# A change to a kernel

A Trainium2 kernel in raw Bass. Each change is traced through the code before it is run; then its result is given, and at the end why.

## The inputs

From the reference program:

~~~python
kernel_name = 'mk_vit_tower_postln_d1_tok_img1024_r4_6b3ebd'
~~~

The reference program's inputs, by name, type and shape:

~~~text
x: float32 [16, 3, 96, 96]
L0_tok_W_lin: float32 [256, 768]
L0_tok_b_lin: float32 [256]
L0_tok_class_token: float32 [1, 1, 256]
L0_tok_position_embeddings: float32 [1, 37, 256]
L0_attn_Wq: float32 [256, 1024]
L0_attn_Wk: float32 [256, 1024]
L0_attn_Wv: float32 [256, 512]
L0_attn_Wa: float32 [256, 8]
L0_attn_Wb: float32 [256, 8]
L0_attn_Wg: float32 [256, 512]
L0_attn_Wo: float32 [512, 256]
L0_attn_A_log: float32 [8]
L0_attn_dt_bias: float32 [8]
L0_attn_conv_q: float32 [1024, 4]
L0_attn_conv_k: float32 [1024, 4]
L0_attn_conv_v: float32 [512, 4]
L0_attn_o_norm_w: float32 [64]
L0_ffn_weight_q: int8 [256, 256]
L0_ffn_weight_scale: float32 [256]
L0_ffn_bias: float32 [256]
~~~

## The kernel

This version passes the check below. Parts that the changes do not touch are left out, as marked.

~~~python
from contextlib import ExitStack
import numpy as np
import concourse.bass as bass
from concourse import mybir
F32 = mybir.dt.float32
BF16 = mybir.dt.bfloat16
I8 = mybir.dt.int8
I32 = mybir.dt.int32
ALU = mybir.AluOpType
ACT = mybir.ActivationFunctionType
AX = mybir.AxisListType
P = 128
NSEQ, T = 16, 37
NCP = NSEQ // 2
SEAT = 64
NTOK = NSEQ * T
HSEQ = NSEQ // 2
HTOK = HSEQ * T
D = 256
DC = D // P
NF = 6
NPATCH = T - 1
HPATCH = HSEQ * NPATCH
H, KD, VD = 8, 128, 64
NPAIR = H // 2
NCH = 2 * H
KS = 4
ROWS = SEAT + T
XW = 2 * T
DROWS = 48
BETA_ROW = 32
EPS_NORM2 = 1e-12
EPS_RMS = 1e-5
EPS_LN = 1e-5
EPS_Q = 1e-6
EULER = float(np.e)
MAGIC = 12582912.0
WARM = 8
CUTS = (0, 8, 18, 28, T)
FIRST_STEP = T - 1
OUT_ROWS = ((28, T), (18, 28), (8, 18), (4, 8), (0, 4))
NDRAM = 3
NOUT = len(OUT_ROWS)
PIECES = ((0, 512), (512, NTOK))
FIRST_PIECES = ((0, HTOK), (HTOK, 512), (512, NTOK))
N_FIRST = 13 + NOUT
N_ZEROED = N_FIRST + 3
NT = 5
TAIL = NTOK - (NT - 1) * P
GROUPS = ((0, 1), (2, 3), (4,))
NG = len(GROUPS)
LN_STEPS = tuple(2 * len(g) + 1 for g in GROUPS)
Q_STEPS = tuple(len(g) + 2 for g in GROUPS)
def rows_of(n):
    return P if n < NT - 1 else TAIL
def group_of(n):
    return n // 2
def vit_layer(nc, xT, wlin, wq, wk, wv, wg, wab, wo, pos, vecs, taps, adt, onw, idn, wffn, fvec, out):
    with ExitStack() as ctx:
        def sb(name, shape, dt=F32):
            return ctx.enter_context(nc.sbuf_tensor(name, shape, dt))
        def bank2(name):
            return ctx.enter_context(nc.psum_tensor(name, [P, 2, 512], F32))
        def sem(name):
            return ctx.enter_context(nc.semaphore(name))
        def scratch(name, shape):
            return nc.dram_tensor(name, shape, F32, kind="Internal").ap()
        z_rows = scratch("z_rows", (BETA_ROW + H, NTOK))
        e_rows = scratch("e_rows", (H, 2, NCP, DROWS, XW))
        w_rows = [scratch(f"w_rows{j}", (2, hi - lo, SEAT, T)) for j, (lo, hi) in enumerate(OUT_ROWS[:NDRAM])]
        x_sb = sb("x_sb", [P, 2, NF, HPATCH])
        wlin_sb = sb("wlin_sb", [P, NF, D])
        ident = sb("ident", [P, P])
        pos_sb = sb("pos_sb", [P, DC, T])
        vec_sb = sb("vec_sb", [P, 2, DC])
        tap_sb = sb("tap_sb", [P, NPAIR * 5 * KS])
        wab_sb = sb("wab_sb", [P, DC, BETA_ROW + H])
        adt_sb = sb("adt_sb", [P, 2])
        onw_sb = sb("onw_sb", [P, 1])
        wkq_sb = sb("wkq_sb", [P, 2, NPAIR, DC, 2 * KD])
        wv_sb = sb("wv_sb", [P, NPAIR, DC, 2 * VD])
        wg_sb = sb("wg_sb", [P, NPAIR, DC, 2 * VD])
        wo_sb = sb("wo_sb", [P, NPAIR, D])
        wf8 = sb("wf8", [P, DC * D // 4], I32)
        wf = sb("wf", [P, DC, D], BF16)
        fv_sb = sb("fv_sb", [P, 2, D])
        idb16 = sb("idb16", [P, P], BF16)
        hT = sb("hT", [P, DC, NTOK])
        clsp = sb("clsp", [P, DC])
        posb = sb("posb", [P, DC, NPATCH])
        conv = [sb(f"conv{j}", [P, NTOK]) for j in range(3)]
        KQ = sb("KQ", [P, H, NSEQ, 2, T])
        squares = sb("squares", [P, H, NTOK])
        qsq = [squares[:, j, :] for j in range(H)]
        e_sb = [sb(f"e_sb{j}", [P, NCP * XW]) for j in range(3)]
        z_sb = sb("z_sb", [BETA_ROW + H, NTOK])
        za, zb, zabs, ztanh, btanh, zpos, alpha_pos, alpha_neg, alpha_row, beta = [
            sb(n, [P, T]) for n in ("za", "zb", "zabs", "ztanh", "btanh", "zpos", "alpha_pos", "alpha_neg", "alpha_row", "beta")]
        expA = sb("expA", [P, 1])
        euler = sb("euler", [P, 1])
        silu_warm = sb("silu_warm", [P, 1])
        diag = sb("diag", [P, T * T])
        dec = sb("dec", [P, T * T])
        X = sb("X", [P, T, 2, T])
        n2c, rk2, cs, nk, rn = [sb(n, [P, T]) for n in ("n2c", "rk2", "cs", "nk", "rn")]
        tmp = sb("tmp", [P, 19 * 18])
        Ls = sb("Ls", [P, T, T])
        half_c = sb("half_c", [P, 1])
        Wout = [sb(f"Wout{j}", [P, hi - lo, T]) for j, (lo, hi) in enumerate(OUT_ROWS)]
        Wt = sb("Wt", [ROWS, NCP, H, T])
        xv = [sb(f"xv{j}", [P, NTOK]) for j in range(2)]
        vdiag = sb("vdiag", [P, NPAIR * KS, P])
        vT = [sb(f"vT{j}", [P, NSEQ * SEAT]) for j in range(2)]
        Vt = wkq_sb[:, :, :, :, :].rearrange("p a b c d -> p (a b c d)").rearrange("p (q n c) -> p q n c", q=NPAIR, c=P)
        ones = sb("ones", [P, VD])
        blk = sb("blk", [P, P])
        nqe = x_sb[:, :, :, :].rearrange("p a f n -> p (a f n)")[:, 0:NPAIR * NTOK].rearrange("p (q t) -> p q t", t=NTOK)
        gateT = sb("gateT", [P, NPAIR, NTOK])
        norm_tiles = squares[:, NPAIR:2 * NPAIR, :].rearrange("p q (x t) -> p (q x) t", x=2)
        osq = [norm_tiles[:, j, :] for j in range(2)]
        rs_o = [norm_tiles[:, 2 + j, :] for j in range(6)]
        OT = squares[:, 0:NPAIR, :]
        mq_bias = sb("mq_bias", [P, 1])
        q_bias = sb("q_bias", [P, 1])
        mhalf_c = sb("mhalf_c", [P, 4])
        kq_flat = KQ[:, :, :, :, :].rearrange("p h n x t -> p (h n x t)")
        def tiles_in(j):
            return kq_flat[:, j * NT * D:(j + 1) * NT * D].rearrange("p (n d) -> p n d", d=D)
        h1, h1b, hr, f2, x2, res = [tiles_in(j) for j in range(6)]
        alpha = wlin_sb[:, :, :].rearrange("p j d -> p (j d)")[:, 0:T * T].rearrange("p (s t) -> p s t", t=T)
        wlin_flat = wlin_sb[:, :, :].rearrange("p j d -> p (j d)").bitcast(BF16)
        hq = wlin_flat[:, 0:NT * D].rearrange("p (n d) -> p n d", d=D)
        hqT = wlin_flat[:, NT * D:2 * NT * D].rearrange("p (n c t) -> p n c t", c=DC, t=P)
        st1 = sb("st1", [P, NT, 6])
        mv1 = sb("mv1", [P, NT, 2])
        rs1 = sb("rs1", [P, NT])
        amax = sb("amax", [P, NT])
        qs = sb("qs", [P, NT])
        rqs = sb("rqs", [P, NT])
        st2 = sb("st2", [P, NT, 6])
        mv2 = sb("mv2", [P, NT, 2])
        ve = sb("ve", [P, 2, NT])
        rs2 = sb("rs2", [P, NT])
        nm1 = sb("nm1", [P, NT])
        nmr = sb("nmr", [P, NT])
        warm = sb("warm", [P, 512], BF16)
        PB = [bank2(f"PB{j}") for j in range(3)]
        SC = bank2("SC")
        def flat(j):
            return PB[j][:, :, :].rearrange("p a b -> p (a b)")[:, 0:NTOK]
        BANK = [PB[j][:, x, :] for j in range(3) for x in range(2)] + [SC[:, 0, :]]
        PX = [BANK[n // 2][0:rows_of(n), n % 2 * D:n % 2 * D + D] for n in range(NT)]
        PF = PX
        PO = BANK[3:7]
        PSS = SC[:, 1, 0:HTOK]
        PQT = [PO[group_of(n)].bitcast(BF16)[:, (n % 2) * DC * P:(n % 2 + 1) * DC * P].rearrange("p (c t) -> p c t", c=DC)[:, :, 0:rows_of(n)]
               for n in range(NT)]
        small_loaded = sem("small_loaded")
        patch_loaded = [sem(f"patch_loaded{j}") for j in range(NF)]
        late_patch_loaded = [sem(f"late_patch_loaded{j}") for j in range(NF)]
        wk_loaded = [sem(f"wk_loaded{p}") for p in range(NPAIR)]
        wq_loaded = [sem(f"wq_loaded{p}") for p in range(NPAIR)]
        ident_loaded = sem("ident_loaded")
        wv_loaded = sem("wv_loaded")
        wg_loaded = sem("wg_loaded")
        tail_loaded = sem("tail_loaded")
        zeroed = sem("zeroed")
        warm_zeroed = sem("warm_zeroed")
        patch_done = sem("patch_done")
        h_step = sem("h_step")
        z_done = sem("z_done")
# ... lines 172 to 213 left out
        ss_done = sem("ss_done")
        ssn_made = sem("ssn_made")
        rsl_made = sem("rsl_made")
        rs_made = sem("rs_made")
        og_made = sem("og_made")
        ot_made = sem("ot_made")
        wo_ready = sem("wo_ready")
        ffn_weights_made = sem("ffn_weights_made")
# ... lines 222 to 242 left out
        def by_parity(x):
            return x.rearrange("p (n s t) -> p s n t", s=2, t=T)
        W_READS = 16 * 2 * NDRAM
        W_DIRECT = 16 * 2 * sum(hi - lo for lo, hi in OUT_ROWS[NDRAM:])
        block = ctx.enter_context(nc.Block())
        def steps_before(s):
            return 2 * (FIRST_STEP - s)
        def e_store(q, h, par):
            return q.dma_start(e_rows[h, par].rearrange("n s c -> s n c"),
                               e_sb[h % 3][par * SEAT:par * SEAT + DROWS, :].rearrange("s (n c) -> s n c", c=XW))
        def x_read(q, h):
            return q.dma_start(X[h:P:H, :, :, :].rearrange("p s x t -> p (s x t)"),
                               e_rows[h].rearrange("x n s c -> (x n) (s c)")[:, 0:T * XW])
        def w_store(q, j, par):
            return q.dma_start(w_rows[j][par].rearrange("s p t -> p s t"), Wout[j][par * SEAT:(par + 1) * SEAT, :, :])
        def w_read(q, j, par):
            lo, hi = OUT_ROWS[j]
            return q.dma_start(Wt[par * SEAT + lo:par * SEAT + hi, :, :, :].rearrange("s n h t -> s (n h t)"),
                               w_rows[j][par].rearrange("s p t -> s (p t)"))
        def w_row(q, j, par, s):
            to = par * SEAT + s
            return q.dma_start(Wt[to:to + 1, :, :, :].rearrange("s n h t -> s (n h t)"),
                               Wout[j][par * SEAT:(par + 1) * SEAT, s - OUT_ROWS[j][0], :])
# ... lines 266 to 302 left out
            def rows_back(j):
                sp.wait_ge(w_stored[j], 32)
                for par in range(2):
                    w_read(sp, j, par).then_inc(w_early, 16)
            def rows_direct(j):
                sp.wait_ge(wout_made[j], 1)
                for s in range(*OUT_ROWS[j]):
                    w_row(sp, j, 0, s).then_inc(w_last, 16)
# ... lines 311 to 327 left out
        def _(gp):
            gp.memset(diag[:, :], 0.0).then_inc(zeroed, 1)
            for j in range(2):
                gp.memset(vT[j][:, :].rearrange("p (n s) -> p n s", s=SEAT)[:, :, T:], 0.0).then_inc(zeroed, 1)
            gp.memset(ones[:, :], 1.0).then_inc(zeroed, 1)
            gp.memset(blk[:, :], 0.0).then_inc(zeroed, 1)
            for j in range(NOUT):
                gp.memset(Wout[j][:, :, :], 0.0).then_inc(zeroed, 1)
            gp.memset(mq_bias[:, :], -EPS_NORM2 * EPS_RMS).then_inc(zeroed, 1)
            gp.memset(q_bias[:, :], EPS_NORM2 * EPS_RMS).then_inc(zeroed, 1)
            gp.memset(mhalf_c[:, :], -0.5).then_inc(zeroed, 1)
            gp.memset(half_c[:, :], 0.5).then_inc(zeroed, 1)
# ... lines 340 to 348 left out
            def tap_diagonals():
                gp.wait_ge(ident_loaded, 16)
                gp.wait_ge(small_loaded, 16 * 5)
                for p in range(NPAIR):
                    for d in range(KS):
                        i = (p * 5 + 4) * KS + KS - 1 - d
                        gp.tensor_scalar(vdiag[:, p * KS + d, :], ident[:, :], tap_sb[:, i:i + 1], None, ALU.mult).then_inc(vdiag_made, 1)
            def square_q(h):
                gp.wait_ge(silu_done, 2 * h + 2)
                q = KQ[:, h, :, 1, :]
                gp.tensor_tensor(qsq[h].rearrange("p (n t) -> p n t", t=T), q, q, ALU.mult).then_inc(qsq_made, 1)
            def out_weights():
                gp.wait_ge(tail_loaded, 16 * 4)
                gp.tensor_scalar(wo_sb[:, :, :], wo_sb[:, :, :], onw_sb[:, 0:1], None, ALU.mult).then_inc(wo_ready, 1)
            def ffn_weights():
                gp.tensor_copy(wf[:, :, :].rearrange("p c n -> p (c n)"), wf8[:, :].bitcast(I8)).then_inc(ffn_weights_made, 1)
                gp.wait_ge(ident_loaded, 16)
                gp.tensor_copy(idb16[:, :], ident[:, :]).then_inc(ffn_weights_made, 1)
            def decays():
                gp.wait_ge(small_loaded, 16 * 5)
                gp.tensor_tensor(expA[:, :], euler[:, :], adt_sb[:, 0:1], ALU.pow).then_inc(adt_exp, 1)
                gp.wait_ge(alpha_act, 2)
                gp.tensor_scalar(ztanh[:, :], ztanh[:, :], 0.5, 0.5, ALU.mult, ALU.add).then_inc(alpha_pool, 1)
                gp.wait_ge(alpha_pool, 1)
                gp.wait_ge(adt_exp, 1)
                gp.tensor_tensor(alpha_neg[:, :], ztanh[:, :], expA[:, :].broadcast_to([P, T]), ALU.pow).then_inc(alpha_pool, 1)
                gp.wait_ge(zpos_made, 1)
                gp.tensor_tensor(alpha_pos[:, :], euler[:, :].broadcast_to([P, T]), zpos[:, :], ALU.pow).then_inc(alpha_pool, 1)
                gp.wait_ge(alpha_pool, 3)
                gp.tensor_tensor(alpha_row[:, :], alpha_neg[:, :], alpha_pos[:, :], ALU.mult).then_inc(alpha_pool, 1)
            def row_norm():
                gp.wait_ge(solve_pre, 3)
                gp.tensor_tensor(nk[:, :], n2c[:, :], half_c[:, :].broadcast_to([P, T]), ALU.pow).then_inc(nk_made, 1)
                gp.wait_ge(nk_made, 1)
                gp.tensor_tensor(rn[:, :], cs[:, :], nk[:, :], ALU.mult).then_inc(rn_made, 1)
            def row_out(j):
                lo, hi = OUT_ROWS[j]
                t0 = max(c for c in CUTS if c <= lo)
                gp.wait_ge(rn_made, 1)
                gp.wait_ge(zeroed, N_ZEROED)
                gp.wait_ge(solve_step, steps_before(lo))
                gp.tensor_tensor(Wout[j][:, :, t0:], X[:, lo:hi, 1, t0:], rn[:, lo:hi].unsqueeze(2).broadcast_to([P, hi - lo, T - t0]),
                                 ALU.mult).then_inc(wout_made[j], 1)
            gp.wait_ge(zeroed, N_ZEROED)
            gp.wait_ge(patch_done, 2 * DC)
# ... lines 394 to 403 left out
            def deviation(g, norm):
                step, rs, made = ((ln1_step, rs1, rs1_made), (ln2_step, rs2, rs2_made))[norm]
                t = slice(GROUPS[g][0], GROUPS[g][-1] + 1)
                gp.wait_ge(step[g], LN_STEPS[g])
                gp.tensor_tensor(rs[:, t], ve[:, norm, t], mhalf_c[:, 0:len(GROUPS[g])], ALU.pow).then_inc(made, 1)
            def with_bias(n):
                gp.wait_ge(h1_made, n + 1)
                r = rows_of(n)
                gp.tensor_tensor(h1b[0:r, n, :], h1[0:r, n, :], fv_sb[0:r, 1, :], ALU.add).then_inc(h1b_made, 1)
            def residual(n):
                gp.wait_ge(scaled_made, n + 1)
                gp.wait_ge(h1b_made, n + 1)
                gp.tensor_tensor(x2[:, n, :], f2[:, n, :], h1b[:, n, :], ALU.add).then_inc(x2_made[0], 1)
            deviation(0, 0)
            with_bias(0)
# ... lines 419 to 430 left out
        def _(act):
# ... lines 432 to 436 left out
            def bank_of(c):
                return flat((c + 2) % 3)
            def tap0(c):
                act.wait_ge(proj_done, c + 1)
                if c > 2:
                    act.wait_ge(silu_done, c - 2)
                i = ((c // 4) * 5 + c % 4) * KS + KS - 1
                act.activation(conv[c % 3][:, :], bank_of(c), ACT.Copy,
                               scale=tap_sb[:, i:i + 1]).then_inc(conv0_made, 1)
            def silu(c):
                act.wait_ge(tapped, 3 * c + 3)
                act.activation(KQ[:, c // 2, :, c % 2, :], conv[c % 3][:, :].rearrange("p (n t) -> p n t", t=T), ACT.Silu).then_inc(silu_done, 1)
            def copy_e(h):
                act.wait_ge(scores_done, h + 1)
                if h > 2:
                    act.wait_ge(e_stored[(h - 3) % 2], 32 * ((h - 3) // 2 + 1))
                act.activation(e_sb[h % 3][:, :].rearrange("p (b c) -> p b c", b=2), SC[:, :, 0:NCP * XW // 2], ACT.Copy).then_inc(e_copied, 1)
            def unit_bank(u):
                return flat(u % 3)
            def copy_xv(p):
                act.wait_ge(unit_done, p + 1)
                if p > 1:
                    act.wait_ge(vconv_done, p - 1)
                act.activation(xv[p % 2][:, :], unit_bank(p), ACT.Copy).then_inc(xv_copied, 1)
            def silu_v(p):
                act.wait_ge(vconv_done, p + 1)
                if p > 1:
                    act.wait_ge(vtrans_done, p - 1)
                act.activation(vT[p % 2][:, :].rearrange("p (b n s) -> p b n s", b=2, s=SEAT)[:, :, :, 0:T],
                               PB[p % 3][:, :, 0:HTOK].rearrange("p b (n t) -> p b n t", t=T), ACT.Silu).then_inc(v_silu, 1)
            def scaled_l(first, last):
                for s in range(first, last - 1, -1):
                    if s == FIRST_STEP:
                        act.wait_ge(solve_pre, 3)
                    if s + 1 in CUTS[1:]:
                        act.wait_ge(decayed, len(CUTS) - CUTS.index(s + 1))
                    act.activation(Ls[:, s, 0:s], X[:, 0:s, 0, s], ACT.Copy, scale=cs[:, s:s + 1]).then_inc(l_scaled, 1)
            def copy_vt(p):
                act.wait_ge(vtrans_done, p + 1)
                act.activation(Vt[0:ROWS, p, :, :].rearrange("p (b n) c -> p b (n c)", b=2), SC[0:ROWS, :, :], ACT.Copy).then_inc(v_copied, 1)
            def gate(p, u):
                act.wait_ge(unit_done, u + 1)
                act.activation(gateT[:, p, :], unit_bank(u), ACT.Silu).then_inc(unit_taken, 1)
            def q_floor(p, u):
                act.wait_ge(unit_done, u + 1)
                act.activation(nqe[:, p, :], unit_bank(u), ACT.Relu, bias=mq_bias[:, 0:1],
                               scale=EPS_RMS).then_inc(unit_taken, 1)
            act.wait_ge(small_loaded, 16 * 5)
            act.activation(silu_warm[:, :], adt_sb[:, 0:1], ACT.Silu)
            tap0(0)
            act.wait_ge(z_done, 1)
            act.activation(z_sb[:, :].rearrange("p (a n) -> p a n", a=2), SC[0:BETA_ROW + H, :, 0:HTOK], ACT.Copy).then_inc(z_copied, 1)
            tap0(1)
            silu(0)
# ... lines 491 to 495 left out
            act.wait_ge(z_loaded, 16 * 4)
            act.activation(zabs[:, :], za[:, :], ACT.Abs, bias=adt_sb[:, 1:2]).then_inc(zabs_made, 1)
            act.activation(btanh[:, :], zb[:, :], ACT.Tanh, scale=0.5).then_inc(alpha_act, 1)
            act.wait_ge(zabs_made, 1)
            act.activation(ztanh[:, :], zabs[:, :], ACT.Tanh, scale=0.5).then_inc(alpha_act, 1)
            silu(3)
            copy_e(0)
# ... lines 503 to 515 left out
            silu(9)
            copy_e(3)
            tap0(11)
            silu(10)
            tap0(12)
            silu(11)
            copy_e(4)
            tap0(13)
            silu(12)
            copy_e(5)
            tap0(14)
            silu(13)
            tap0(15)
            act.wait_ge(alpha_pool, 4)
            act.wait_ge(alpha_zeroed, 1)
            act.activation(alpha[:, :, 1:], alpha_row[:, 1:].unsqueeze(1).broadcast_to([P, T, T - 1]), ACT.Copy).then_inc(alpha_spread, 1)
            silu(14)
            copy_e(6)
            silu(15)
            copy_xv(0)
            copy_e(7)
            act.wait_ge(e_copied, H)
            e_store(act, H - 1, 1).then_inc(late_e_stored, 16)
            copy_xv(1)
            silu_v(0)
            copy_xv(2)
            scaled_l(FIRST_STEP, 29)
            silu_v(1)
            copy_vt(0)
            copy_xv(3)
            scaled_l(28, 20)
            silu_v(2)
            copy_vt(1)
            silu_v(3)
            copy_vt(2)
            scaled_l(19, 1)
            copy_vt(3)
            for p in range(NPAIR):
                gate(p, 4 + p)
            for p in range(NPAIR):
                q_floor(p, 8 + p)
            def square_o(i):
                act.wait_ge(o_done, i + 1)
                if i > 1:
                    act.wait_ge(ss_done, i - 1)
                for s in range(2):
                    act.activation(by_parity(osq[i % 2])[:, s], PO[(2 * i + s) % 4][:, 0:HTOK // 2].rearrange("p (n t) -> p n t", t=T),
                                   ACT.Square).then_inc(osq_made, 1)
            def log_ss(i):
                act.wait_ge(ssn_made, i + 1)
                act.activation(rs_o[i % 6], rs_o[i % 6], ACT.Ln, bias=q_bias[:, 0:1]).then_inc(rsl_made, 1)
            def inverse_root(i):
                act.wait_ge(rsl_made, i + 1)
                act.activation(rs_o[i % 6], rs_o[i % 6], ACT.Exp, scale=-0.5).then_inc(rs_made, 1)
            def norm1(n):
                act.wait_ge(nm1_made, group_of(n) + 1)
                r = rows_of(n)
                act.activation(h1[0:r, n, :], PX[n], ACT.Identity, bias=nm1[0:r, n:n + 1],
                               scale=rs1[0:r, n:n + 1]).then_inc(h1_made, 1)
            def rounded(n):
                g, r = group_of(n), rows_of(n)
                act.wait_ge(q_step[g], Q_STEPS[g])
                act.activation(hr[0:r, n, :], h1[0:r, n, :], ACT.Copy, bias=MAGIC, scale=rqs[0:r, n:n + 1]).then_inc(hr_made, 1)
            def integers(n):
                r = rows_of(n)
                act.wait_ge(hr_made, n + 1)
                act.activation(hq[0:r, n, :], hr[0:r, n, :], ACT.Copy, bias=-MAGIC).then_inc(hq_made, 1)
            def norm2(n):
                act.wait_ge(nmr_made, 1)
                act.activation(res[:, n, :], x2[:, n, :], ACT.Identity, bias=nmr[:, n:n + 1],
                               scale=rs2[:, n:n + 1]).then_inc(res_made, 1)
            for j in range(NDRAM, NOUT):
                act.wait_ge(wout_made[j], 1)
                for s in range(*OUT_ROWS[j]):
                    w_row(act, j, 1, s).then_inc(w_last, 16)
            act.activation(silu_warm[:, :], expA[:, :], ACT.Ln)
            square_o(0)
            square_o(1)
            log_ss(0)
            square_o(2)
            log_ss(1)
            square_o(3)
            log_ss(2)
            square_o(4)
            log_ss(3)
            square_o(5)
            log_ss(4)
            square_o(6)
            inverse_root(0)
            square_o(7)
            for i in range(1, 5):
                inverse_root(i)
            for i in range(5, 8):
                log_ss(i)
            for i in range(5, 8):
                inverse_root(i)
            norm1(0)
            norm1(1)
            rounded(0)
            rounded(1)
            integers(0)
            integers(1)
            norm1(2)
            norm1(3)
            norm1(4)
            rounded(2)
            rounded(3)
            integers(2)
            integers(3)
            rounded(4)
            integers(4)
            norm2(0)
            norm2(1)
        @block.vector
        def _(dve):
            dve.memset(warm[:, :], 0.0).then_inc(warm_zeroed, 1)
            dve.wait_ge(small_loaded, 16 * 5)
            for m in range(DC):
                dve.tensor_scalar(posb[:, m, :], pos_sb[:, m, 1:T], vec_sb[:, 0, m:m + 1], None, ALU.add).then_inc(h_step, 1)
            dve.tensor_tensor(clsp[:, :], vec_sb[:, 1, :], pos_sb[:, :, 0], ALU.add).then_inc(h_step, 1)
            dve.wait_ge(h_step, 3)
            hv = hT[:, :, :].rearrange("p c (n t) -> p c n t", t=T)
            for m in range(DC):
                dve.tensor_copy(hv[:, m, :, 0], clsp[:, m:m + 1].broadcast_to([P, NSEQ])).then_inc(h_step, 1)
            for half in range(2):
                for m in range(DC):
                    dve.wait_ge(patch_done, half * DC + m + 1)
                    src = PB[m][:, half, 0:HPATCH].rearrange("p (n t) -> p n t", t=NPATCH)
                    dve.tensor_tensor(hv[:, m, half * HSEQ:(half + 1) * HSEQ, 1:T], src,
                                      posb[:, m:m + 1, :].broadcast_to([P, HSEQ, NPATCH]),
                                      ALU.add).then_inc(h_step, 1)
            def conv_taps(c):
                y = conv[c % 3][:, :].rearrange("p (n t) -> p n t", t=T)
                x = flat((c + 2) % 3).rearrange("p (n t) -> p n t", t=T)
                for d in range(1, KS):
                    if d == 1:
                        dve.wait_ge(conv0_made, c + 1)
                    else:
                        dve.wait_ge(tapped, 3 * c + d - 1)
                    i = ((c // 4) * 5 + c % 4) * KS + KS - 1 - d
                    dve.scalar_tensor_tensor(y[:, :, d:], x[:, :, 0:T - d], tap_sb[:, i:i + 1], y[:, :, d:],
                                             ALU.mult, ALU.add).then_inc(tapped, 1)
            conv_taps(0)
            conv_taps(1)
            conv_taps(2)
            conv_taps(3)
            dve.wait_ge(z_loaded, 16 * 4)
            dve.tensor_scalar(zpos[:, :], za[:, :], adt_sb[:, 1:2], 0.0, ALU.add, ALU.max).then_inc(z_step, 1)
            dve.wait_ge(z_step, 1)
            dve.wait_ge(adt_exp, 1)
            dve.tensor_scalar(zpos[:, :], zpos[:, :], expA[:, 0:1], -1.0, ALU.mult, ALU.mult).then_inc(zpos_made, 1)
            conv_taps(4)
            conv_taps(5)
            conv_taps(6)
            conv_taps(7)
            dve.wait_ge(alpha_act, 1)
            dve.tensor_scalar(beta[:, :], btanh[:, :], 1.0, None, ALU.add).then_inc(beta_dve, 1)
            for c in range(8, 12):
                conv_taps(c)
# ... lines 675 to 679 left out
            dve.wait_ge(zeroed, N_ZEROED)
            dve.tensor_tensor_scan(dec[:, :], alpha[:, :, :].rearrange("p s t -> p (s t)"), diag[:, :], 0.0, ALU.mult, ALU.add).then_inc(decay_scanned, 1)
            dve.wait_ge(x_loaded, 16 * H)
            x_flat = X[:, :, :, :].rearrange("p s x t -> p (s x t)")
            dve.tensor_scalar(n2c[:, :], x_flat[:, 0:T * XW:XW + 1], EPS_NORM2, None, ALU.max).then_inc(solve_pre, 1)
            dve.wait_ge(solve_pre, 1)
            dve.reciprocal(rk2[:, :], n2c[:, :]).then_inc(solve_pre, 1)
            dve.wait_ge(solve_pre, 2)
            dve.wait_ge(beta_dve, 1)
            dve.tensor_tensor(cs[:, :], rk2[:, :], beta[:, :], ALU.mult).then_inc(solve_pre, 1)
            dve.wait_ge(decay_scanned, 1)
            def decay(b):
                lo, hi = CUTS[b], CUTS[b + 1]
                part = X[:, 0:hi, :, lo:hi]
                dve.tensor_tensor(part, part, dec[:, :].rearrange("p (s t) -> p s t", t=T)[:, 0:hi, lo:hi]
                                  .unsqueeze(2).broadcast_to([P, hi, 2, hi - lo]), ALU.mult).then_inc(decayed, 1)
            for b in range(len(CUTS) - 2, -1, -1):
                decay(b)
            def solve(s):
                rows = T - s
                if s + 1 in CUTS[1:]:
                    dve.wait_ge(decayed, len(CUTS) - CUTS.index(s + 1))
                if s < FIRST_STEP:
                    dve.wait_ge(solve_step, steps_before(s))
                dve.wait_ge(l_scaled, FIRST_STEP - s + 1)
                part = tmp[:, 0:s * rows].rearrange("p (s t) -> p s t", t=rows)
                dve.tensor_tensor(part, X[:, s:s + 1, 1, s:T].broadcast_to([P, s, rows]),
                                  Ls[:, s, 0:s].unsqueeze(2).broadcast_to([P, s, rows]), ALU.mult).then_inc(solve_step, 1)
                dve.wait_ge(solve_step, steps_before(s) + 1)
                dve.tensor_tensor(X[:, 0:s, 1, s:T], X[:, 0:s, 1, s:T], part, ALU.subtract).then_inc(solve_step, 1)
            def late_row_out(j):
                lo, hi = OUT_ROWS[j]
                dve.wait_ge(rn_made, 1)
                dve.wait_ge(zeroed, N_ZEROED)
                dve.wait_ge(solve_step, steps_before(lo))
                dve.tensor_tensor(Wout[j][:, :, :], X[:, lo:hi, 1, :], rn[:, lo:hi].unsqueeze(2).broadcast_to([P, hi - lo, T]),
                                  ALU.mult).then_inc(wout_made[j], 1)
            for s in range(FIRST_STEP, OUT_ROWS[NDRAM][0], -1):
                solve(s)
            late_row_out(NDRAM)
            for s in range(OUT_ROWS[NDRAM][0], 0, -1):
                solve(s)
            late_row_out(NDRAM + 1)
            def gated(i):
                p, half = i % NPAIR, i // NPAIR
                t = slice(half * HTOK, (half + 1) * HTOK)
                dve.wait_ge(unit_taken, p + 1)
                for s in range(2):
                    dve.wait_ge(osq_made, 2 * i + s + 1)
                    dve.tensor_tensor(by_parity(OT[:, p, t])[:, s], PO[(2 * i + s) % 4][:, 0:HTOK // 2].rearrange("p (n t) -> p n t", t=T),
                                      by_parity(gateT[:, p, t])[:, s], ALU.mult).then_inc(og_made, 1)
            def with_floor(i):
                p, half = i % NPAIR, i // NPAIR
                t = slice(half * HTOK, (half + 1) * HTOK)
                dve.wait_ge(ss_done, i + 1)
                dve.wait_ge(unit_taken, NPAIR + p + 1)
                if i > 5:
                    dve.wait_ge(ot_made, i - 5)
                dve.tensor_tensor(rs_o[i % 6], PSS, nqe[:, p, t], ALU.add).then_inc(ssn_made, 1)
            def normed(i):
                p, half = i % NPAIR, i // NPAIR
                t = slice(half * HTOK, (half + 1) * HTOK)
                dve.wait_ge(rs_made, i + 1)
                dve.wait_ge(og_made, 2 * i + 2)
                dve.tensor_tensor(OT[:, p, t], OT[:, p, t], rs_o[i % 6], ALU.mult).then_inc(ot_made, 1)
            def moments(g, norm, step):
                st, mv = ((st1, mv1), (st2, mv2))[norm]
                k = len(GROUPS[g])
                t = slice(GROUPS[g][0], GROUPS[g][-1] + 1)
                for i, n in enumerate(GROUPS[g]):
                    r = rows_of(n)
                    dve.wait_ge(step[g], i + 1)
                    dve.bn_aggr(mv[0:r, n, :], st[0:r, n, :]).then_inc(step[g], 1)
                dve.wait_ge(step[g], 2 * k)
                dve.tensor_scalar(ve[:, norm, t], mv[:, t, 1], EPS_LN, None, ALU.add).then_inc(step[g], 1)
            def bank_full(n):
                return min(n // 2 * 2 + 2, NT)
            def stats(g):
                for n in GROUPS[g]:
                    r = rows_of(n)
                    dve.wait_ge(x1_done, bank_full(n))
                    dve.bn_stats(st1[0:r, n, :], PX[n]).then_inc(ln1_step[g], 1)
                moments(g, 0, ln1_step)
            def centre(g, mv, rs, nm, made, done):
                t = slice(GROUPS[g][0], GROUPS[g][-1] + 1)
                dve.wait_ge(made, g + 1)
                dve.scalar_tensor_tensor(nm[:, t], mv[:, t, 0], -1.0, rs[:, t], ALU.mult, ALU.mult).then_inc(done, 1)
            def q_scale(g):
                t = slice(GROUPS[g][0], GROUPS[g][-1] + 1)
                for n in GROUPS[g]:
                    r = rows_of(n)
                    dve.wait_ge(h1_made, n + 1)
                    dve.tensor_reduce(amax[0:r, n:n + 1], h1[0:r, n, :], AX.X, ALU.max, apply_absolute_value=True).then_inc(q_step[g], 1)
                dve.wait_ge(q_step[g], len(GROUPS[g]))
                dve.tensor_scalar(qs[:, t], amax[:, t], EPS_Q, 1.0 / 127.0, ALU.max, ALU.mult).then_inc(q_step[g], 1)
                dve.wait_ge(q_step[g], len(GROUPS[g]) + 1)
                dve.reciprocal(rqs[:, t], qs[:, t]).then_inc(q_step[g], 1)
            def clip(g):
                for n in GROUPS[g]:
                    dve.wait_ge(qT_done, GROUPS[g][-1] + 1)
                    dve.tensor_scalar(hqT[:, n, :, 0:rows_of(n)], PQT[n], -128.0, 127.0, ALU.max, ALU.min).then_inc(hqT_made, 1)
            def scaled(g):
                for n in GROUPS[g]:
                    r = rows_of(n)
                    dve.wait_ge(ffn_done, bank_full(n))
                    dve.scalar_tensor_tensor(f2[0:r, n, :], PF[n], qs[0:r, n:n + 1], fv_sb[0:r, 0, :],
                                             ALU.mult, ALU.mult).then_inc(scaled_made, 1)
            def residuals(g):
                for n in GROUPS[g]:
                    r = rows_of(n)
                    dve.wait_ge(scaled_made, n + 1)
                    dve.wait_ge(h1b_made, n + 1)
                    dve.tensor_tensor(x2[0:r, n, :], f2[0:r, n, :], h1b[0:r, n, :], ALU.add).then_inc(x2_made[g], 1)
            def stats2(g):
                for i, n in enumerate(GROUPS[g]):
                    r = rows_of(n)
                    dve.wait_ge(x2_made[g], i + 1)
                    dve.bn_stats(st2[0:r, n, :], x2[0:r, n, :]).then_inc(ln2_step[g], 1)
                moments(g, 1, ln2_step)
            def late_norm2(g):
                dve.wait_ge(rs2_made, g + 1)
                for n in GROUPS[g]:
                    r = rows_of(n)
                    dve.tensor_scalar(res[0:r, n, :], x2[0:r, n, :], mv2[0:r, n, 0:1], rs2[0:r, n:n + 1],
                                      ALU.subtract, ALU.mult).then_inc(late_res_made, 1)
            gated(0)
            gated(1)
            with_floor(0)
            gated(2)
            with_floor(1)
            gated(3)
            with_floor(2)
            gated(4)
            with_floor(3)
            gated(5)
            with_floor(4)
            gated(6)
            with_floor(5)
            normed(0)
            gated(7)
            normed(1)
            with_floor(6)
            normed(2)
            with_floor(7)
            normed(3)
            normed(4)
            normed(5)
            stats(0)
            normed(6)
            normed(7)
            centre(0, mv1, rs1, nm1, rs1_made, nm1_made)
            q_scale(0)
            stats(1)
            stats(2)
            clip(0)
            centre(1, mv1, rs1, nm1, rs1_made, nm1_made)
            centre(2, mv1, rs1, nm1, rs1_made, nm1_made)
            scaled(0)
            q_scale(1)
            q_scale(2)
            stats2(0)
            clip(1)
            clip(2)
            centre(0, mv2, rs2, nmr, rs2_made, nmr_made)
            scaled(1)
            residuals(1)
            scaled(2)
            residuals(2)
            stats2(1)
            stats2(2)
            late_norm2(1)
            late_norm2(2)
        @block.tensor
        def _(pe):
            pe.wait_ge(warm_zeroed, 1)
            for i in range(WARM):
                pe.matmul((SC, PB[2], PB[1], PB[0])[i // 2][:, i % 2, :], warm[:, 0:P], warm[:, :], start=True, stop=True)
            for half in range(2):
                for j in range(NF):
                    if half == 0:
                        pe.wait_ge(patch_loaded[j], 32)
                    else:
                        pe.wait_ge(late_patch_loaded[j], 16)
                    for m in range(DC):
                        mm = pe.matmul(PB[m][:, half, 0:HPATCH], wlin_sb[:, j, m * P:(m + 1) * P],
                                       x_sb[:, half, j, :], start=(j == 0), stop=(j == NF - 1))
                        if j == NF - 1:
                            mm.then_inc(patch_done, 1)
            def project(c):
                p, h, x = c // 4, c // 2 % 2, c % 2
                pe.wait_ge((wk_loaded, wq_loaded)[x][p], 16)
                if c > 2:
                    pe.wait_ge(tapped, 3 * (c - 2))
                for lo, hi in FIRST_PIECES if c == 0 else PIECES:
                    if c == 0:
                        pe.wait_ge(h_step, 7 if hi == HTOK else 9)
                    for k in range(DC):
                        mm = pe.matmul(flat((c + 2) % 3)[:, lo:hi], wkq_sb[:, x, p, k, h * KD:(h + 1) * KD],
                                       hT[:, k, lo:hi], start=(k == 0), stop=(k == DC - 1))
                mm.then_inc(proj_done, 1)
            def scores(h):
                pe.wait_ge(silu_done, 2 * h + 2)
                if h == 0:
                    pe.wait_ge(z_copied, 1)
                else:
                    pe.wait_ge(e_copied, h)
                for n in range(NCP):
                    for s in range(2):
                        mm = pe.matmul(SC[s * SEAT:s * SEAT + T, n // 4, (n % 4) * XW:(n % 4 + 1) * XW], KQ[:, h, 2 * n + s, 0, :],
                                       KQ[:, h, 2 * n + s, :, :].rearrange("p x t -> p (x t)"), start=True, stop=True)
                mm.then_inc(scores_done, 1)
            def alpha_beta():
                for half in range(2):
                    for k in range(DC):
                        mm = pe.matmul(SC[0:BETA_ROW + H, half, 0:HTOK], wab_sb[:, k, :],
                                       hT[:, k, half * HTOK:(half + 1) * HTOK], start=(k == 0), stop=(k == DC - 1))
                mm.then_inc(z_done, 1)
            def unit_free(u):
                if u < 3:
                    pe.wait_ge(tapped, 3 * (NCH - 2 + u))
                elif u < 7:
                    pe.wait_ge(v_silu, u - 2)
                else:
                    pe.wait_ge(unit_taken, u - 6)
            def from_h(u, p, wt):
                unit_free(u)
                for lo, hi in PIECES:
                    for k in range(DC):
                        mm = pe.matmul(flat(u % 3)[:, lo:hi], wt[:, p, k, :], hT[:, k, lo:hi], start=(k == 0), stop=(k == DC - 1))
                mm.then_inc(unit_done, 1)
            def v_convolved(p):
                pe.wait_ge(vdiag_made, NPAIR * KS)
                pe.wait_ge(xv_copied, p + 1)
                for half in range(2):
                    t = slice(half * HTOK, (half + 1) * HTOK)
                    x = xv[p % 2][:, t].rearrange("p (n t) -> p n t", t=T)
                    y = PB[p % 3][:, half, 0:HTOK].rearrange("p (n t) -> p n t", t=T)
                    for d in range(KS):
                        mm = pe.matmul(y[:, :, d:], vdiag[:, p * KS + d, :], x[:, :, 0:T - d], start=(d == 0), stop=(d == KS - 1))
                mm.then_inc(vconv_done, 1)
            def q_norms(u, p):
                pe.wait_ge(qsq_made, 2 * p + 2)
                unit_free(u)
                for lo, hi in PIECES:
                    for h in range(2):
                        mm = pe.matmul(flat(u % 3)[h * VD:(h + 1) * VD, lo:hi], ones[:, :], qsq[2 * p + h][:, lo:hi], start=True, stop=True)
                mm.then_inc(unit_done, 1)
            def v_trans(p):
                pe.wait_ge(v_silu, p + 1)
                if p == 0:
                    pe.wait_ge(e_copied, H)
                else:
                    pe.wait_ge(v_copied, p)
                for n in range(NCP):
                    mm = pe.transpose(SC[0:ROWS, n // 4, (n % 4) * P:(n % 4 + 1) * P], vT[p % 2][:, n * P:n * P + ROWS], ident[:, :])
                mm.then_inc(vtrans_done, 1)
            pe.wait_ge(small_loaded, 16 * 5)
# ... lines 937 to 987 left out
            def keep_busy(count):
                for _ in range(count):
                    pe.matmul(PO[0], warm[:, 0:P], warm[:, :], start=True, stop=True)
            def stay_awake(count):
                for _ in range(count):
                    pe.matmul(SC[:, 1, HTOK:512], warm[:, 0:P], warm[:, 0:512 - HTOK], start=True, stop=True)
            def output(i):
                p, half = i % NPAIR, i // NPAIR
                pe.wait_ge(v_copied, NPAIR)
                pe.wait_ge(w_early, W_READS)
                pe.wait_ge(w_last, W_DIRECT)
                if i > 1:
                    pe.wait_ge(og_made, 2 * i - 2)
                for n in range(half * NCP // 2, (half + 1) * NCP // 2):
                    for s in range(2):
                        r = slice(s * SEAT, s * SEAT + T)
                        at = (n - half * NCP // 2) * T
                        for h in range(2):
                            mm = pe.matmul(PO[(2 * i + s) % 4][h * VD:(h + 1) * VD, at:at + T], Vt[r, p, n, h * VD:(h + 1) * VD],
                                           Wt[r, n, 2 * p + h, :], start=True, stop=True)
                mm.then_inc(o_done, 1)
            def square_sums(i):
                pe.wait_ge(osq_made, 2 * i + 2)
                if i > 0:
                    pe.wait_ge(ssn_made, i)
                else:
                    pe.wait_ge(v_copied, NPAIR)
                pe.matmul(PSS, blk[:, :], osq[i % 2], start=True, stop=True).then_inc(ss_done, 1)
            def out_project(i, tiles):
                p = i % NPAIR
                pe.wait_ge(wo_ready, 1)
                pe.wait_ge(ot_made, i + 1)
                for n in tiles:
                    t = slice(n * P, n * P + rows_of(n))
                    last = p == NPAIR - 1
                    mm = pe.matmul(PX[n], OT[:, p, t], wo_sb[:, p, :], start=False, stop=(last and n not in (0, 2)))
                    if last:
                        mm.then_inc(x1_done, 1)
            def q_trans(n):
                r = rows_of(n)
                pe.wait_ge(hq_made, n + 1)
                for c in range(DC):
                    mm = pe.transpose(PQT[n][:, c, :], hq[0:r, n, c * P:(c + 1) * P], idb16[0:r, 0:r])
                mm.then_inc(qT_done, 1)
            def ffn(n):
                pe.wait_ge(hqT_made, n + 1)
                for c in range(DC):
                    mm = pe.matmul(PF[n], hqT[:, n, c, 0:rows_of(n)], wf[:, c, :], start=(c == 0), stop=(c == DC - 1))
                mm.then_inc(ffn_done, 1)
            pe.wait_ge(ffn_weights_made, 2)
            for s in range(12, 1, -1):
                pe.wait_ge(solve_step, steps_before(s))
                keep_busy(3 if s > 5 else 2)
            pe.wait_ge(wout_made[NOUT - 1], 1)
            keep_busy(12)
            output(0)
            output(1)
            square_sums(0)
            output(2)
            square_sums(1)
            output(3)
            square_sums(2)
            output(4)
            square_sums(3)
            output(5)
            square_sums(4)
            output(6)
            square_sums(5)
            output(7)
            square_sums(6)
            out_project(0, (0, 1))
            square_sums(7)
            for i in range(1, NPAIR):
                out_project(i, (0, 1))
            out_project(4, (2, 3, 4))
            stay_awake(24)
            for i in range(5, 8):
                out_project(i, (2, 3))
            for i in range(5, 8):
                out_project(i, (4,))
            for g in range(NG):
                for n in GROUPS[g]:
                    q_trans(n)
                for n in GROUPS[g]:
                    ffn(n)
def by_pair(w, width):
    return w.reshape(DC, P, NPAIR, width).transpose(2, 1, 0, 3)
def kernel(**inputs):
    import concourse.bacc as bacc
    from concourse.bass_utils import run_bass_kernel_spmd as run
    a = {k: np.asarray(v) for k, v in inputs.items()}
    g = lambda n: a["L0_" + n]
    x = a["x"].reshape(NSEQ, 3, 6, 16, 6, 16).transpose(1, 3, 5, 0, 2, 4).reshape(NF, P, 2, HPATCH).transpose(2, 0, 1, 3)
    wlin = g("tok_W_lin").T.reshape(NF, P, D)
    pos = g("tok_position_embeddings")[0].T.reshape(DC, P, T).transpose(1, 0, 2)
    vecs = np.stack([g("tok_b_lin").reshape(DC, P).T, g("tok_class_token").reshape(DC, P).T], 1)
    ck = g("attn_conv_k").reshape(NPAIR, 2, KD, KS)
    cq = g("attn_conv_q").reshape(NPAIR, 2, KD, KS)
    cv = g("attn_conv_v").reshape(NPAIR, 2 * VD, KS)
    taps = np.stack([ck[:, 0], cq[:, 0], ck[:, 1], cq[:, 1], cv], 1)
    wab = np.zeros((D, BETA_ROW + H), np.float32)
    wab[:, 0:H] = g("attn_Wa")
    wab[:, BETA_ROW:] = g("attn_Wb")
    adt = np.tile(np.stack([g("attn_A_log"), g("attn_dt_bias")], 1), (NSEQ, 1))
    arrays = {
        "xT": x, "wlin": wlin,
        "wq": by_pair(g("attn_Wq"), 2 * KD), "wk": by_pair(g("attn_Wk"), 2 * KD),
        "wv": by_pair(g("attn_Wv"), 2 * VD).transpose(1, 0, 2, 3), "wg": by_pair(g("attn_Wg"), 2 * VD).transpose(1, 0, 2, 3),
        "wab": wab.reshape(DC, P, BETA_ROW + H).transpose(1, 0, 2),
        "wo": g("attn_Wo").reshape(NPAIR, P, D).transpose(1, 0, 2), "pos": pos, "vecs": vecs,
        "taps": taps.transpose(2, 0, 1, 3).reshape(P, -1),
        "adt": adt,
        "onw": np.concatenate([g("attn_o_norm_w")] * 2).reshape(P, 1),
        "idn": np.eye(P, dtype=np.float32),
        "wffn": np.ascontiguousarray(g("ffn_weight_q").T.reshape(DC, P, D).transpose(1, 0, 2)).reshape(P, DC * D).view(np.int32),
        "fvec": np.stack([g("ffn_weight_scale"), g("ffn_bias")]),
    }
    arrays = {k: np.ascontiguousarray(v) for k, v in arrays.items()}
    nc = bacc.Bacc("TRN2", target_bir_lowering=False, num_devices=1)
    args = [nc.dram_tensor(k, v.shape, mybir.dt.from_np(v.dtype), kind="ExternalInput").ap() for k, v in arrays.items()]
    out = nc.dram_tensor("out_rows", (NTOK, D), F32, kind="ExternalOutput").ap()
    vit_layer(nc, *args, out)
    r = run(nc, [arrays], core_ids=[0])
    return np.ascontiguousarray(r.results[0]["out_rows"].reshape(NSEQ, T, D))
~~~

## The check

Each version is built for the chip and then run in the instruction-level simulator with its race detector on. The run must end, and the outputs must be finite and agree with the reference within bounds. A version can fail by a data race, a semaphore race, a deadlock, NaN or inf, wrong values, a read of memory that it has not written, or a refusal by the build. The simulator fills memory that was never written with NaN and refuses most reads of bytes that still belong to an earlier tile.

## Change 1, to the kernel above

~~~diff
--- before.py
+++ after.py
@@ -601,13 +601,11 @@
             square_o(5)
             log_ss(4)
             square_o(6)
-            inverse_root(0)
+            log_ss(5)
             square_o(7)
-            for i in range(1, 5):
-                inverse_root(i)
-            for i in range(5, 8):
-                log_ss(i)
-            for i in range(5, 8):
+            log_ss(6)
+            log_ss(7)
+            for i in range(8):
                 inverse_root(i)
             norm1(0)
             norm1(1)
~~~

### Trace

1. The diff has one hunk, in the ScalarE queue.
   - After `square_o(6)`, `inverse_root(0)` becomes `log_ss(5)`.
   - After `square_o(7)`, the loop `inverse_root(1..4)` is replaced by `log_ss(6)` and `log_ss(7)`.
   - The two last loops merge into `for i in range(8): inverse_root(i)`.
   - Touched: the tiles `rs_o[i % 6]` and the semaphores `ssn_made`, `rsl_made` and `rs_made`. No shape, bank or tile changes.

2. Counts. Before and after, there are eight `log_ss` and eight `inverse_root` calls, each in ascending order, so `rsl_made` and `rs_made` both still end at 8. Each increment is attached to its ACTIVATE. Operands and engines are unchanged, so legality is not in question. Only the order of waits on the queue is new.

3. First moved call, `log_ss(5)`: `act.wait_ge(ssn_made, i + 1)`, so it needs 6. The sixth increment comes from `with_floor(5)` on VectorE, which stands after `gated(6)` and before `normed(0)`. Does it depend on anything now behind `log_ss(5)`?
   - `gated(6)` waits `osq_made` 13 and then 14, both from `square_o(6)`, which precedes `log_ss(5)`.
   - `with_floor(5)` waits `ss_done` 6, from `square_sums(5)`. That waits `osq_made` 12 (`square_o(5)`) and `ssn_made` 5 (`with_floor(4)`).
   - Its `if i > 5` wait does not apply for i = 5.
   
   So 6 arrives and `log_ss(5)` runs. It transforms `rs_o[5]`, a slot written once so far.

4. `square_o(7)` waits `o_done` 8 and `ss_done` 6.
   - `output(7)` on TensorE waits `og_made` 12, met by `gated(5)`. It stands after `square_sums(5)`, which step 3 shows runs.
   - `ss_done` 6 is that same `square_sums(5)`.
   
   So `square_o(7)` runs and `osq_made` reaches 16.

5. `log_ss(6)` waits `ssn_made` 7, that is `with_floor(6)`. The VectorE order is `with_floor(5)`, `normed(0)`, `gated(7)`, `normed(1)`, `with_floor(6)`. Can VectorE reach `with_floor(6)` while ScalarE stands at `log_ss(6)`?
   - `normed(0)` executes `dve.wait_ge(rs_made, i + 1)`, so it needs `rs_made` 1.
   - The only increments of `rs_made` printed are in `inverse_root`: `ACT.Exp, scale=-0.5).then_inc(rs_made, 1)`.
   - In the new order, `inverse_root(0)` comes after `log_ss(6)` and `log_ss(7)`. At this point `rs_made` is 0.
   
   VectorE therefore stops at `normed(0)` with `ssn_made` at 6, and ScalarE stops at `log_ss(6)` wanting 7.

6. Could a queue pass over its blocked instruction? The Trainium skill says the ScalarE and VectorE queues are strict FIFO, and that only TensorE may reorder, pulling weight loads ahead. `inverse_root(0)` therefore cannot overtake `log_ss(6)`, nor `with_floor(6)` overtake `normed(0)`.

7. A second link closes the same cycle independently of that VectorE order. `with_floor(6)` contains `if i > 5: dve.wait_ge(ot_made, i - 5)`, so it wants `ot_made` 1, made by `normed(0)`. This wait protects slot `rs_o[6 % 6]`, that is `rs_o[0]`, which still holds the root for i = 0. With six slots for eight units, units 6 and 7 cannot be filled until units 0 and 1 have been consumed, and the new order asks for all eight logs before any root.

8. TensorE at the stop: `square_sums(6)` waits `osq_made` 14 and `ssn_made` 6, both met, so it runs. Then `out_project(0, (0, 1))` waits `ot_made` 1, which never comes. Its `x1_done` is never raised, so every later LayerNorm step waits as well. No other engine prints an increment of `rs_made` or `ssn_made`; the declaration gap at lines 172 to 213 and the unprinted lines at 937 to 987 precede these calls.

9. Other candidates: could a race show before the stop? `log_ss(5)` reads `rs_o[5]` after `ssn_made` 6, attached to the write by `with_floor(5)`. `square_o(7)` writes `osq[1]` after `ss_done` 6, so `square_sums(5)` has finished reading it. The bank accesses before the stop have the same waits as before, so the reordering opens no conflicting access.

10. Weighing: the cycle is `log_ss(6)` → `with_floor(6)` → `normed(0)` → `inverse_root(0)` → behind `log_ss(6)`. It holds on every schedule, because no timing can supply `rs_made` 1. No earlier fault turned up in steps 3, 4 and 9. The forecast is a deadlock, with ScalarE waiting on `ssn_made` 7 and VectorE on `rs_made` 1.

Verdict before the run: it deadlocks (chance of passing: 2 in 100).

### Result

The version deadlocked.

~~~text
DeadlockException: Deadlock detected!
simulate(): machine quiescent with 30 timeline(s) still parked — deadlock:
  core 0 I-161: parked on SemWait { wait: SyncWait { sync_type: semaphore, id: 213, ant_name: Some("res_made"), wait_mode: sem_ge_imm, wait_value: Some(2), wait_reg: None }, receive_overhead_ns: 0 }
  core 0 I-1822: parked on SemWait { wait: SyncWait { sync_type: semaphore, id: 185, ant_name: Some("ot_made"), wait_mode: sem_ge_imm, wait_value: Some(1), wait_reg: None }, receive_overhead_ns: 29 }
  core 0 I-263: parked on SemWait { wait: SyncWait { sync_type: semaphore, id: 189, ant_name: Some("ln1_step0"), wait_mode: sem_ge_imm, wait_value: Some(5), wait_reg: None }, receive_overhead_ns: 35 }
[cut]
~~~

## Trying a fix

Steps 5 and 7 found this cycle. The cut message's `ot_made` 1 fits the stop of `out_project(0, (0, 1))` in step 8; `ln1_step0` 5 and `res_made` 2 lie downstream. Eight logs first need eight slots, with both last floors and `square_sums(7)` ahead of unit 0's root.

~~~diff
--- before.py
+++ after.py
@@ -119,5 +119,5 @@
         norm_tiles = squares[:, NPAIR:2 * NPAIR, :].rearrange("p q (x t) -> p (q x) t", x=2)
         osq = [norm_tiles[:, j, :] for j in range(2)]
-        rs_o = [norm_tiles[:, 2 + j, :] for j in range(6)]
+        rs_o = [norm_tiles[:, 2 + j, :] for j in range(6)] + [conv[0][:, j * HTOK:(j + 1) * HTOK] for j in range(2)]
         OT = squares[:, 0:NPAIR, :]
         mq_bias = sb("mq_bias", [P, 1])
@@ -564,8 +564,8 @@
             def log_ss(i):
                 act.wait_ge(ssn_made, i + 1)
-                act.activation(rs_o[i % 6], rs_o[i % 6], ACT.Ln, bias=q_bias[:, 0:1]).then_inc(rsl_made, 1)
+                act.activation(rs_o[i], rs_o[i], ACT.Ln, bias=q_bias[:, 0:1]).then_inc(rsl_made, 1)
             def inverse_root(i):
                 act.wait_ge(rsl_made, i + 1)
-                act.activation(rs_o[i % 6], rs_o[i % 6], ACT.Exp, scale=-0.5).then_inc(rs_made, 1)
+                act.activation(rs_o[i], rs_o[i], ACT.Exp, scale=-0.5).then_inc(rs_made, 1)
             def norm1(n):
                 act.wait_ge(nm1_made, group_of(n) + 1)
@@ -732,7 +732,5 @@
                 dve.wait_ge(ss_done, i + 1)
                 dve.wait_ge(unit_taken, NPAIR + p + 1)
-                if i > 5:
-                    dve.wait_ge(ot_made, i - 5)
-                dve.tensor_tensor(rs_o[i % 6], PSS, nqe[:, p, t], ALU.add).then_inc(ssn_made, 1)
+                dve.tensor_tensor(rs_o[i], PSS, nqe[:, p, t], ALU.add).then_inc(ssn_made, 1)
             def normed(i):
                 p, half = i % NPAIR, i // NPAIR
@@ -740,5 +738,5 @@
                 dve.wait_ge(rs_made, i + 1)
                 dve.wait_ge(og_made, 2 * i + 2)
-                dve.tensor_tensor(OT[:, p, t], OT[:, p, t], rs_o[i % 6], ALU.mult).then_inc(ot_made, 1)
+                dve.tensor_tensor(OT[:, p, t], OT[:, p, t], rs_o[i], ALU.mult).then_inc(ot_made, 1)
             def moments(g, norm, step):
                 st, mv = ((st1, mv1), (st2, mv2))[norm]
@@ -814,10 +812,10 @@
             gated(6)
             with_floor(5)
+            gated(7)
+            with_floor(6)
+            with_floor(7)
             normed(0)
-            gated(7)
             normed(1)
-            with_floor(6)
             normed(2)
-            with_floor(7)
             normed(3)
             normed(4)
@@ -1054,6 +1052,6 @@
             output(7)
             square_sums(6)
+            square_sums(7)
             out_project(0, (0, 1))
-            square_sums(7)
             for i in range(1, NPAIR):
                 out_project(i, (0, 1))
~~~

All floors now precede `normed(0)`, and `square_sums(7)` needs only `osq_made` 16 and `ssn_made` 7, so `log_ss(7)` gets its count. Each unit owns its slot, which makes the dropped `ot_made` wait needless. `conv[0]` holds exactly two more `HTOK` tiles without new space; its last printed reader, `silu(15)`, precedes `unit_taken` on ScalarE. The remaining risk is an unprinted use of `conv[0]`, which is unlikely. Chance of passing: 91 in 100.

The patched version passed the check.

The run confirms that the eight logs can precede every root, and no race showed on `conv[0]`. The patch cures the cycle, though the hunks were only tested together and nothing was run on a chip. It gives up the place of `normed(0)` and `normed(1)` ahead of `with_floor(6)` and that of `normed(2)` ahead of `with_floor(7)`, and `out_project(0, (0, 1))` now waits behind `square_sums(7)`. No other printed place shows the same slip.

## Why change 1 failed

The rule comes from the code: two in-order programs deadlock when each holds a wait that only an instruction behind the other's wait can meet. Before change 1, `inverse_root(0)` stood before `square_o(7)` and needed only `rsl_made` 1, so the root came before any log of units 6 and 7. The printed part of the message shows neither `ssn_made` 7 nor `rs_made` 1, the two waits of the cycle; they follow from the code. By the Trainium skill's queue order a chip would hang too (not run).

The trace in hindsight. Steps 5 and 6 decided it and reached the right forecast.

Step 8 names the wrong call in "Its `x1_done` is never raised": `out_project(0, (0, 1))` has p = 0, so `last` is false and it raises none; `out_project(3, (0, 1))` and the calls with i = 7 do. The conclusion that LayerNorm waits still holds.

Step 8 also stopped at `out_project` without noting that `square_sums(7)` stands behind it, an order that alone bars `log_ss(7)`. The patched version had to swap the two.

Step 7 is false in that `rs_o[0]` "still holds the root for i = 0": at this stop `log_ss(0)` has run and `inverse_root(0)` has not, so the slot holds the logarithm. Step 1 is false in "The two last loops merge": the last two loops were `log_ss(5..7)` and `inverse_root(5..7)`. The new loop gathers `inverse_root(0)` and the two `inverse_root` loops, while the `log_ss` loop is split into three single calls.

To carry over. When one engine's calls are regrouped so that all of one stage precede the next, check on every other engine whether the producer that a later item of the first stage waits for stands behind a consumer of the second. Count the slots too: six slots cannot hold eight pending units.
